# A change to a kernel

A Trainium2 kernel in raw Bass. Each change is traced through the code before it is run; then its result is given, and at the end why.

## The inputs

The reference program's inputs, by name, type and shape:

~~~text
x: float32 [16, 64, 512]
ctx_4096: float32 [16, 64, 512]
pos_BxS2: int32 [16, 64]
mask_BxSxS2_ik0: int32 [16, 64, 64]
L0_attn_mask: int32 [512, 512]
L0_attn_weight: float32 [512, 512]
L0_attn_bias: float32 [512]
L0_xattn_Wq: float32 [512, 4096]
L0_xattn_Wk: float32 [512, 1024]
L0_xattn_Wv: float32 [512, 1024]
L0_xattn_Wo: float32 [4096, 512]
L0_ffn_A: float32 [4, 16, 512]
L0_ffn_B: float32 [4, 512, 16]
L0_ffn_Wr: float32 [4, 512]
~~~

## The kernel

This version passes the check below. Parts that the changes do not touch are left out, as marked.

~~~python
from contextlib import ExitStack
import numpy as np
import concourse.bass as bass
from concourse import mybir
F32 = mybir.dt.float32
F32R = mybir.dt.float32r
I32 = mybir.dt.int32
ALU = mybir.AluOpType
ACT = mybir.ActivationFunctionType
AX = mybir.AxisListType
P = 128
HALF = P // 2
BANK = 512
HEADS, KV_HEADS, HEAD_DIM = 32, 8, 128
GROUP = HEADS // KV_HEADS
MAX_POS = 512
THETA = 10000.0
SPARSE_BLOCK = 32
EXPERTS, RANK = 4, 16
ER = EXPERTS * RANK
LORA_SCALE = 16.0 / 4.0
# ... lines 22 to 26 left out
C_IOTA = C_BLOCKS + P
C_TRIL = C_IOTA + MAX_POS // P
C_END = C_TRIL + EXPERTS * EXPERTS
# ... lines 30 to 43 left out
def decoder_layer(nc, x, ctx_in, pos, smask, w_mask, w_attn, bias, wq, wk, wv, wo, lora_a, lora_b, w_router,
                  consts, out):
    B, S, E = x.shape
    TOK = B * S
    TILES = TOK // P
    CH = E // P
    UTOK = BANK
    UTILES = UTOK // P
    UB = UTOK // S
    PAIRS = KV_HEADS // 2
    PW = 2 * HEAD_DIM
    HW = GROUP * HEAD_DIM
    UNITS = TOK // UTOK
# ... lines 57 to 61 left out
    pos_row = pos.rearrange("b s -> (b s)")
    v_dram = nc.dram_tensor("v_scratch", (2, KV_HEADS, P, TILES, HEAD_DIM), F32, kind="Internal").ap()
    with ExitStack() as stack:
        def sb(name, shape, dt=F32):
            return stack.enter_context(nc.sbuf_tensor(name, shape, dt))
        def sem(name):
            return stack.enter_context(nc.semaphore(name))
        bank = [stack.enter_context(nc.psum_tensor(f"bank{i}", [P, BANK], F32)) for i in range(8)]
# ... lines 70 to 78 stand in the diff
        xnT_hi = sb("xnT_hi", [P, CH, TOK], F32R)
        xnT_lo = sb("xnT_lo", [P, CH, TOK], F32R)
        xacc = sb("xacc", [P, TILES, E])
# ... lines 82 to 94 left out
        wv_hi, wv_lo = (m[:, half:2 * half].rearrange("p (c n) -> p c n", c=CH) for m in (mid_hi, mid_lo))
        extra_hi, extra_lo = (m[:, half:half + BANK] for m in (mid_hi, mid_lo))
        oT_hi, oT_lo = (m[:, :].rearrange("p (h t) -> p h t", h=GROUP) for m in (mid_hi, mid_lo))
        raw = sb("raw", [P, TILES, E])
# ... lines 99 to 106 stand in the diff
        wv_raw = q_mem[:, CH * PW:2 * CH * PW].rearrange("p (c n) -> p c n", c=CH)
        q_rot = q_mem[:, :].rearrange("p (hp b h q) -> p hp b h q", hp=2, b=UB, h=2)
        k_rot = sb("k_rot", [P, KV_HEADS, TOK])
        w_rows = k_rot[:, 4:6, :].rearrange("p a (b n) -> p (a b) n", n=E)
        m_rows = k_rot[:, 6:8, :].rearrange("p a (b n) -> p (a b) n", n=E)
        ffn = k_rot[:, 0:6, :].rearrange("p a (b n) -> p (a b) n", n=E)
        ffn_norm, ffn_xT, ffn_out = ffn[:, 0:4, :], ffn[:, 4:8, :], ffn[:, 8:12, :]
        gated = k_rot[:, 6, 0:2 * ER].rearrange("p (i n) -> p i n", i=2)
        rope_tmp = sb("rope_tmp", [P, 4, UTOK])
        swapped, cos_part = rope_tmp[:, 0:2, :], rope_tmp[:, 2:4, :]
        pos_f = rope_tmp[:, 0:2, :].rearrange("p a b -> p (a b)")
        pos_i = rope_tmp[:, 2:4, :].rearrange("p a b -> p (a b)").bitcast(I32)
# ... lines 119 to 124 stand in the diff
        xn1T_hi, xn1T_lo = late[:, 8 * BANK:9 * BANK], late[:, 9 * BANK:10 * BANK]
# ... lines 126 to 129 left out
        arT = sb("arT", [P, CH, ER + EXPERTS])
        bT = sb("bT", [ER, E])
        stats = sb("stats", [P, 2, 6])
        mean_var = sb("mean_var", [P, 2, 2])
        var_eps = sb("var_eps", [P, 2, 1])
        rstd = sb("rstd", [P, 2, 1])
        minus_half = sb("minus_half", [P, 1])
# ... lines 137 to 142 left out
        logit = sb("logit", [P, 2, EXPERTS])
        cmp_gt = sb("cmp_gt", [P, 2, EXPERTS, EXPERTS])
        cmp_eq = sb("cmp_eq", [P, 2, EXPERTS, EXPERTS])
        g_rank = sb("g_rank", [P, 2, EXPERTS])
        g_exp = sb("g_exp", [P, 2, EXPERTS])
        g_sel = sb("g_sel", [P, 2, EXPERTS])
# ... lines 149 to 155 stand in the diff
        d_x = [sem(f"d_x{i}") for i in range(TILES)]
        d_wk, d_wv, d_wq, d_wo, d_v = (sem(n) for n in ("d_wk", "d_wv", "d_wq", "d_wo", "d_v"))
        d_vhi = [sem(f"d_vhi{i}") for i in range(2)]
        d_vlo = [sem(f"d_vlo{i}") for i in range(2)]
        d_out = sem("d_out")
        qk_filled, qk_act, qk_dve = sem("qk_filled"), sem("qk_act"), sem("qk_dve")
        block_filled, block_copied = sem("block_filled"), sem("block_copied")
        v_filled, v_act, v_dve = sem("v_filled"), sem("v_act"), sem("v_dve")
        tr_filled, tr_act, tr_dve = sem("tr_filled"), sem("tr_act"), sem("tr_dve")
        wo_filled, x_added = sem("wo_filled"), sem("x_added")
        scores_ready, pT_ready, p_hi, p_lo = sem("scores_ready"), sem("pT_ready"), sem("p_hi"), sem("p_lo")
        o_filled, o_hi, o_lo = sem("o_filled"), sem("o_hi"), sem("o_lo")
        wk_hi_done, wk_split, wv_hi_done, wv_split = (sem(n) for n in ("wk_hi_done", "wk_split", "wv_hi_done", "wv_split"))
# ... lines 169 to 174 stand in the diff
        rope_sin, rotated = sem("rope_sin"), sem("rotated")
        capped, maxed, shift_done, exp_done, summed, inverted, probs_ready = (sem(n) for n in (
            "capped", "maxed", "shift_done", "exp_done", "summed", "inverted", "probs_ready"))
        f_mg, f_logit, f_max, f_cmp, f_centred, f_exp, f_rank, f_chosen, f_sum, f_inv, f_scale, f_gated, f_gT, f_gT_copied, f_y, f_out = (
# ... lines 179 to 189 stand in the diff
        LAST = KV_HEADS * UNITS - 1
        def norm1_index(p):
            return 0 if isinstance(p, int) and p == 0 else 2 * p - 1
# ... lines 193 to 213 left out
        def _(sp):
            def load_ctx(n):
                sp.dma_start(raw[:, n, :], ctx_rows[n * P:(n + 1) * P, :]).then_inc(d_ctx[n], 16)
            def load_x(n):
                sp.dma_start(xacc[:, n, :], x_rows[n * P:(n + 1) * P, :]).then_inc(d_x[n], 16)
            def load_pair(dst, src, p, done):
                sp.dma_start(dst, src.rearrange("(c k) n -> k c n", k=P)[:, :, bass.ds(p * PW, PW)]).then_inc(done, 16)
            def load_wq(g):
                sp.dma_start(wq_raw, wq.rearrange("(c k) n -> k c n", k=P)[:, :, bass.ds(g * HW, HW)]).then_inc(d_wq, 16)
# ... lines 223 to 234 stand in the diff
            load_pair(wk_raw, wk, 0, d_wk)
            load_x(0)
            load_x(1)
            sp.dma_start(w_rows, w_attn.rearrange("(c p) k -> p c k", p=P)).then_inc(d_w, 16)
            sp.wait_ge(tr_filled, TILES)
# ... lines 240 to 250 stand in the diff
                    sp.dma_start(
                        v_dram[part, bass.ds(2 * p, 2), :, 2 * v:2 * v + 2, :].rearrange("g p t d -> p g (t d)"),
# ... lines 253 to 259 stand in the diff
                load_pair(wk_raw, wk, p + 1, d_wk)
# ... lines 261 to 286 left out
            def load_v(g, first=False):
# ... lines 288 to 294 left out
                sp.dma_start(v_low.bitcast(F32), v_dram[1, bass.ds(g, 1)].rearrange("o k t d -> (o k) t d")).then_inc(d_v, 16)
            for n in range(2):
# ... lines 297 to 302 stand in the diff
                sp.wait_ge(wq_split, CH * (g + 1))
                load_wq(g + 1)
                sp.wait_ge(wo_split, GROUP * (g + 1))
# ... lines 306 to 314 left out
        def _(pe):
            def mm3(dst, lhs, rhs, first, last):
                pe.matmul(dst, lhs[0], rhs[0], start=first, stop=False)
                pe.matmul(dst, lhs[0], rhs[1], start=False, stop=False)
                return pe.matmul(dst, lhs[1], rhs[0], start=False, stop=last)
            def transpose_tile(dst, rows, n=CH):
# ... lines 321 to 333 stand in the diff
            pe.wait_ge(d_ident, 16)
            for n in range(TILES):
                pe.wait_ge(d_ctx[n], 16)
                if n >= 6:
# ... lines 338 to 345 stand in the diff
                pe.wait_ge(hot_done, (t + 1) * (MAX_POS // P))
# ... lines 347 to 351 left out
            pe.wait_ge(blocks_reduced, 1)
# ... lines 353 to 376 stand in the diff
                col = slice(h * HEAD_DIM, (h + 1) * HEAD_DIM)
                for c in range(CH):
                    m = mm3(QK[t][:, :], (wk_hi[:, c, col], wk_lo[:, c, col]),
# ... lines 380 to 384 left out
            def project_k0(n):
                project_k_tile(0, n // 2, n % 2)
            def transpose_norm(p, second):
# ... lines 388 to 398 stand in the diff
                    m = mm3(WO[j][:, :], (hi[:, cols], lo[:, cols]),
                            (wT_hi[:, c, :], wT_lo[:, c, :]), c == 0, c == CH - 1)
# ... lines 401 to 405 left out
            project_k0(1)
            transpose_w(0)
            transpose_w(1)
# ... lines 409 to 423 stand in the diff
                linear(p, 0)
                project_v(p, 3)
                linear(p, 1)
                pe.wait_ge(wk_split, p + 1)
# ... lines 428 to 434 stand in the diff
            project_v(PAIRS - 1, 2)
            project_v(PAIRS - 1, 3)
# ... lines 437 to 451 left out
            def next_q(g, t, h, chunks=range(CH)):
# ... lines 453 to 459 stand in the diff
                    pe.wait_ge(rotated, QK_Q + GROUP * u + 2 * hp + 2)
# ... lines 461 to 465 left out
            def transpose_probs(u):
                for hp in range(2):
                    pe.wait_ge(probs_ready, 2 * u + hp + 1)
                    transpose_tile(SC[hp], probs[:, hp, :]).then_inc(pT_ready, 1)
            def times_v(g, u, t):
                pe.wait_ge(d_v, 16 * 5 * g + 16 * 5)
                pe.wait_ge(p_lo, 4 * u + 4)
                for r in range(2):
                    banks = (TR, SC)[r]
                    for full in (True, False):
                        for i in range(2):
                            for par in range(2):
                                bp = 2 * r + i
                                cols = slice(bp * P, (bp + 1) * P)
                                dst = banks[par][:, i * 256:(i + 1) * 256]
                                tile = t * UTILES + bp
                                if full:
                                    m = pe.matmul(dst, v_twice[:, 2 * tile + par, :], pT[:, par, :, cols],
                                                  start=(i == 0), stop=False, skip_group_check=True)
                                else:
                                    m = pe.matmul(dst, v_low[row_half(par), tile, :], pT[row_half(par), par, :, cols],
                                                  start=False, stop=(i == 1), skip_group_check=True)
                    m.then_inc(o_filled, 1)
# ... lines 489 to 513 left out
            for h in range(GROUP):
                if h < 2:
                    pe.wait_ge(qk_dve, QK_Q - 1 + h)
                else:
# ... lines 518 to 543 stand in the diff
                                      ffn_xT[:, n % UTILES, c * P:(c + 1) * P],
                                      arT[:, c, :], start=(c == 0), stop=(c == CH - 1))
# ... lines 546 to 563 stand in the diff
            output_tile(KV_HEADS - 1, LAST - 1, 0)
            output_tile(KV_HEADS - 1, LAST - 1, 1)
            pe.wait_ge(o_lo, 4 * (LAST - 1) + 4)
# ... lines 567 to 580 stand in the diff
            last_out(2)
            ffn_turn(1)
            ffn_up(2)
            ffn_transpose(2)
            ffn_up(3)
# ... lines 586 to 597 stand in the diff
            def copy(dst, src):
                return act.activation(dst, src, ACT.Copy)
            def tok_tile(m, n):
                return m[:, :, bass.ds(n * P, P)]
            def bank_chunks(b):
                return b[:, :].rearrange("p (c t) -> p c t", c=CH)
# ... lines 604 to 609 left out
            def v_hi_part(p, v):
                act.wait_ge(v_filled, 4 * p + v + 1)
                if not isinstance(p, int) or 2 * p + v // 2 > 0:
                    act.wait_ge(d_vhi[v % 2], 16 * (2 * p + v // 2))
                copy(v_stage(v, 0).bitcast(F32R), v_bank(v)).then_inc(v_act, 1)
            for n in range(TILES):
# ... lines 616 to 622 stand in the diff
            act.wait_ge(d_wk, 16)
            copy(wk_hi, wk_raw).then_inc(wk_hi_done, 1)
            v_hi_part(0, 1)
            for t in range(UNITS):
# ... lines 627 to 629 left out
                copy(cosT[HALF:P, tok], QK[t][0:HALF, :]).then_inc(qk_act, 1)
            act.wait_ge(block_filled, 1)
            copy(block_on[:, :, :].rearrange("p c b -> p (c b)"), WO[0][:, 0:CH * (E // SPARSE_BLOCK)]).then_inc(block_copied, 1)
            v_hi_part(0, 2)
# ... lines 634 to 645 stand in the diff
                if j and hi is xn1T_hi:
                    act.wait_ge(wo_filled, 2 * p + 1)
                copy(hi, TR[j][:, :]).then_inc(tr_act, 1)
# ... lines 649 to 659 left out
            def round_wv(p):
                act.wait_ge(d_wv, 16 * p + 16)
                copy(wv_hi, wv_raw).then_inc(wv_hi_done, 1)
            round_wv(1)
            swap_halves((QK_K, 0), QK[0])
            swap_halves((QK_K, 1), QK[1])
            weight_hi(0)
            weight_hi(1)
# ... lines 668 to 680 stand in the diff
                v_hi_part(p, 2)
                first_norm_hi(p, 1)
                v_hi_part(p, 3)
# ... lines 684 to 735 left out
            round_wq(0)
# ... lines 737 to 764 stand in the diff
            ffn_copy_gT(1)
            ffn_copy_xT(2)
            ffn_exp(2)
# ... lines 768 to 774 stand in the diff
                return dve.tensor_tensor(dst, a, b, op)
            def tok_tile(m, n):
                return m[:, :, bass.ds(n * P, P)]
            def bank_chunks(b):
                return b[:, :].rearrange("p (c t) -> p c t", c=CH)
            def by_batch(a):
                return a.rearrange("p (b k) -> p b k", k=S)
            def lo_part(dst_lo, value, hi):
# ... lines 783 to 804 stand in the diff
                return norm1[:, j, :]
            def norm2_of(j):
                return norm2[:, j, :]
            def first_norm(p):
                layernorm_pair(norm1_index(p), x_rows_of(p), norm1_of)
            def v_lo_part(p, v):
                dve.wait_ge(v_act, 4 * p + v + 1)
                if not isinstance(p, int) or 2 * p + v // 2 > 0:
                    dve.wait_ge(d_vlo[v % 2], 16 * (2 * p + v // 2))
                tt(v_stage(v, 1).bitcast(F32R), v_bank(v), v_stage(v, 0), ALU.subtract).then_inc(v_dve, 1)
            def ctx_lo(n):
# ... lines 816 to 832 stand in the diff
                for c in range(MAX_POS // P):
                    limit, op = {0: (0.0, ALU.max), MAX_POS // P - 1: (float(MAX_POS - 1), ALU.min)}.get(c, (None, None))
                    number = con[:, C_IOTA + c:C_IOTA + c + 1]
                    dst, src = onehot[t][:, c, :], pos_f[:, t * UTOK:(t + 1) * UTOK]
                    if limit is None:
                        dve.tensor_scalar(dst, src, number, None, ALU.is_equal).then_inc(hot_done, 1)
# ... lines 839 to 850 left out
            for t in range(UNITS):
                dve.wait_ge(qk_act, t + 1)
                tok = slice(t * UTOK, (t + 1) * UTOK)
                dve.tensor_scalar(sinT[0:HALF, tok], QK[t][HALF:P, :], -1.0, None, ALU.mult).then_inc(rotated, 1)
                dve.tensor_copy(sinT[HALF:P, tok], QK[t][HALF:P, :]).then_inc(qk_dve, 1)
            dve.wait_ge(block_copied, 1)
            dve.tensor_scalar(block_sum[:, :, :], block_on[:, :, :], 0.0, None, ALU.is_gt).then_inc(blocks_flagged, 1)
            v_lo_part(0, 2)
# ... lines 859 to 865 stand in the diff
                tok = slice(t * UTOK, (t + 1) * UTOK)
                dve.wait_ge(rotated, use[0] + use[1] - 1)
                dve.wait_ge(qk_act, use[0] + use[1] + 1)
                tt(cos_part[:, b, :], src[:, :], cosT[:, tok], ALU.mult).then_inc(qk_dve, 1)
                tt(swapped[:, b, :], swapped[:, b, :], sinT[:, tok], ALU.mult).then_inc(rope_sin, 1)
                dve.wait_ge(rope_sin, n + 1)
                tt(dst, by_batch(cos_part[:, b, :]), by_batch(swapped[:, b, :]), ALU.add).then_inc(rotated, 1)
            def rope_k(p, h, t):
                dst = k_rot[:, bass.ds(2 * p + h, 1), t * UTOK:(t + 1) * UTOK].rearrange("p o k -> p (o k)")
                rope((QK_K + 4 * p, 2 * h + t), QK[t], by_batch(dst), t)
            def first_norm_lo(p, j):
                dve.wait_ge(tr_act, TR_SETUP + 4 * p + j + 1)
                hi, lo = linear_x(p, j)
                lo_part(lo, TR[j][:, :], hi).then_inc(tr_dve, 1)
# ... lines 880 to 883 left out
            def add_linear(p, j):
                rows = x_rows_of(p)(j)
                dve.wait_ge(biased, 2 * p + j + 1)
                dve.wait_ge(wo_filled, 2 * p + j + 1)
                tt(rows, rows, WO[j][:, :], ALU.add).then_inc(x_added, 1)
            def second_norm(p):
# ... lines 890 to 919 stand in the diff
                add_linear(p, 1)
                second_norm(p)
                rope_k(p, 0, 0)
# ... lines 923 to 981 left out
            def add_output(u, t, i, src):
                dve.wait_ge(wo_filled, TILES + UTILES * u + i + 1)
                rows = xacc[:, t * UTILES + i, :]
                tt(rows, rows, src[:, :], ALU.add).then_inc(x_added, 1)
# ... lines 986 to 1011 left out
                unit(g, 1)
# ... lines 1013 to 1109 stand in the diff
            def add_bias(p):
                for j in range(2):
                    pool.wait_ge(ln_out, 2 * norm1_index(p) + j + 1)
# ... lines 1113 to 1119 stand in the diff
            inverse_std(norm1_index(0))
# ... lines 1121 to 1123 left out
            pool.tensor_tensor(w_blocks, w_blocks, block_sum[:, :, :].rearrange("p c b -> p (c b)").unsqueeze(2)
                               .broadcast_to([P, CH * (E // SPARSE_BLOCK), SPARSE_BLOCK]), ALU.mult).then_inc(w_masked, 1)
# ... lines 1126 to 1142 left out
            def split_wo(g):
                for h in range(GROUP):
                    pool.wait_ge(wo_hi_done, GROUP * g + h + 1)
                    lo_part(wo_lo[:, h, :], wo_raw[:, h, :], wo_hi[:, h, :]).then_inc(wo_split, 1)
            split_wq(0)
            inverse_std(norm2_index(PAIRS - 1))
            with pool.Fori(0, KV_HEADS - 1) as g:
# ... lines 1150 to 1157 stand in the diff
    import concourse.bacc as bacc
# ... lines 1159 to 1171 left out
~~~

## The check

Each version is built for the chip and then run in the instruction-level simulator with its race detector on. The run must end, and the outputs must be finite and agree with the reference within bounds. A version can fail by a data race, a semaphore race, a deadlock, NaN or inf, wrong values, a read of memory that it has not written, or a refusal by the build. The simulator fills memory that was never written with NaN and refuses most reads of bytes that still belong to an earlier tile. The race detector takes semaphore waits and drains, with what follows from them, as order. Queue order serves between TensorE's matmuls and transposes, except in the row-tile case below; on another engine it does not order a compute instruction's write after an earlier compute instruction's read, whatever the distance. It also counts as data races, when nothing orders them, two engines on one PSUM bank and 32-partition quadrant, reads included; two matmuls from different row tiles of one tiling mode into one bank and quadrant; and two Pool instructions in which different Q7 cores both read or both write the same 16 partitions, the cores being counted from each operand's start partition. A wait on an engine's compute instruction covers its earlier compute instructions. Most reads of SBUF or PSUM bytes last written under another tensor's name are refused, padding included.

## Change 1, to the kernel above

~~~diff
--- before.py
+++ after.py
@@ -70,9 +70,12 @@
         QK, SC, TR, WO = bank[0:2], bank[2:4], bank[4:6], bank[6:8]
         RING = [*QK, *WO]
         CTX_T = [*TR, *QK, *WO, *TR]
+        W_T = [*TR, *WO]
+        SMALL_T = [WO[0], QK[1]]
         LAST_OUT = [*TR, *SC]
+        GROUPS = [*([2 * k, 2 * k + 1] for k in range(TILES // 2 - 1)), [TILES - 2], [TILES - 1]]
         FFN_X = QK
-        FFN_MG = [WO[0], WO[0], WO[0], WO[1]]
+        FFN_MG = [WO[0], WO[0], WO[0], WO[1], WO[0]]
         FFN_Y = [WO[1], WO[1], WO[1], WO[1], *TR, *SC]
         con = sb("con", [P, C_END])
         ident = con[:, C_IDENT:C_BLOCKS]
@@ -99,8 +102,6 @@
         wq_raw, wo_raw = raw[:, 0:CH, :], raw[:, CH:2 * CH, :]
         norm1, norm2 = raw[:, 0:2, :], raw[:, CH:CH + 2, :]
         bias_bc = raw[:, CH + 2, :]
-        ar_rows = raw[0:ER + EXPERTS, 2, :]
-        b_rows = raw[:, 3, 0:CH * ER].rearrange("p (c r) -> p c r", c=CH)
         gmT = raw[0:ER, CH + 3, 0:2 * P]
         q_mem = sb("q_mem", [P, GROUP * UTOK])
         wk_raw = q_mem[:, 0:CH * PW].rearrange("p (c n) -> p c n", c=CH)
@@ -119,6 +120,8 @@
         onehot = [m[:, :, UTOK:TOK] for m in (xnT_hi, xnT_lo)]
         soft = sb("soft", [P, 4, BANK])
         shifted, probs = soft[:, 0:2, :], soft[:, 2:4, :]
+        ar_rows = soft[0:ER + EXPERTS, 2, :]
+        b_rows = soft[:, 3, 0:CH * ER].rearrange("p (c r) -> p c r", c=CH)
         late = sb("late", [P, 10 * BANK], F32R)
         wT_hi, wT_lo = (late[:, n * CH * E:(n + 1) * CH * E].rearrange("p (c n) -> p c n", c=CH) for n in range(2))
         table = cap[:, :, :].rearrange("p b k -> p (b k)")[:, 0:BANK]
@@ -149,7 +152,7 @@
         g_max = sb("g_max", [P, 2])
         g_sum = sb("g_sum", [P, 2])
         g_inv = sb("g_inv", [P, 2])
-        g_scale = sb("g_scale", [P, TILES // 2, 2])
+        g_scale = sb("g_scale", [P, TILES])
         d_ident, d_con, d_pos, d_mask, d_w, d_bias, d_cap, d_small = (sem(n) for n in (
             "d_ident", "d_con", "d_pos", "d_mask", "d_w", "d_bias", "d_cap", "d_small"))
         d_ctx = [sem(f"d_ctx{i}") for i in range(TILES)]
@@ -169,6 +172,8 @@
         wq_hi_done, wq_split, wo_hi_done, wo_split = (sem(n) for n in ("wq_hi_done", "wq_split", "wo_hi_done", "wo_split"))
         pos_step, hot_done, const_set, cap_step = sem("pos_step"), sem("hot_done"), sem("const_set"), sem("cap_step")
         table_hi_done, table_split = sem("table_hi_done"), sem("table_split")
+        small_turned, small_copied = sem("small_turned"), sem("small_copied")
+        wv0_hi_done, wv0_split = sem("wv0_hi_done"), sem("wv0_split")
         blocks_reduced, blocks_flagged, w_masked = sem("blocks_reduced"), sem("blocks_flagged"), sem("w_masked")
         ln_stats, ln_aggr, ln_var, ln_rstd, ln_out = (sem(n) for n in ("ln_stats", "ln_aggr", "ln_var", "ln_rstd", "ln_out"))
         biased = sem("biased")
@@ -179,11 +184,8 @@
             sem(n) for n in ("f_mg", "f_logit", "f_max", "f_cmp", "f_centred", "f_exp", "f_rank", "f_chosen",
                              "f_sum", "f_inv", "f_scale", "f_gated", "f_gT", "f_gT_copied", "f_y", "f_out"))
         TR_W = TILES
-        TR_AR = TR_W + CH
-        TR_B = TR_AR + 1
-        TR_SETUP = TR_B + 1
+        TR_SETUP = TR_W + CH
         TR_STAGE1 = TR_SETUP + 4 * PAIRS
-        LO_SETUP = TILES + CH
         QK_K = UNITS
         QK_Q = QK_K + KV_HEADS * UNITS
         ADDED_1 = TILES
@@ -223,12 +225,10 @@
             def load_wo(g):
                 sp.dma_start(wo_raw, wo[bass.ds(g * HW, HW), :].rearrange("(h d) n -> d h n", d=P)).then_inc(d_wo, 16)
             sp.dma_start(ident, consts[:, C_IDENT:C_BLOCKS]).then_inc(d_ident, 16)
-            for n in range(4):
-                load_ctx(n)
-            sp.dma_start(pos_i, pos_row.unsqueeze(0).broadcast_to([P, TOK])).then_inc(d_pos, 16)
-            for n in range(4, TILES):
+            for n in range(TILES):
                 load_ctx(n)
             load_pair(wv_raw, wv, 0, d_wv)
+            sp.dma_start(pos_i, pos_row.unsqueeze(0).broadcast_to([P, TOK])).then_inc(d_pos, 16)
             sp.dma_start(con[:, C_BLOCKS:C_END], consts[:, C_BLOCKS:C_END]).then_inc(d_con, 16)
             sp.dma_start(table, consts[:, C_END:C_ALL]).then_inc(d_con, 16)
             sp.dma_start(m_rows.bitcast(I32), w_mask.rearrange("(c p) k -> p c k", p=P)).then_inc(d_mask, 16)
@@ -240,11 +240,6 @@
             sp.dma_start(bias_bc, bias.unsqueeze(0).broadcast_to([P, E])).then_inc(d_bias, 16)
             load_x(2)
             load_x(3)
-            sp.dma_start(ar_rows[0:ER, :], lora_a.rearrange("e r k -> (e r) k")).then_inc(d_small, 16)
-            sp.dma_start(ar_rows[ER:ER + EXPERTS, :], w_router).then_inc(d_small, 16)
-            for c in range(CH):
-                sp.dma_start(b_rows[:, c, :].rearrange("p (e r) -> p e r", e=EXPERTS),
-                             lora_b[:, c * P:(c + 1) * P, :].rearrange("e p r -> p e r")).then_inc(d_small, 16)
             def store_v(p, v):
                 for part, done in enumerate((d_vhi, d_vlo)):
                     sp.wait_ge((v_act, v_dve)[part], 4 * p + v + 1)
@@ -253,7 +248,10 @@
                         soft[:, 2 * (v % 2) + part, :].rearrange("p (g n) -> p g n", g=2),
                     ).then_inc(done[v % 2], 16)
             def next_wv(p):
-                sp.wait_ge(wv_split, p + 1)
+                if isinstance(p, int) and p == 0:
+                    sp.wait_ge(wv0_split, CH)
+                else:
+                    sp.wait_ge(wv_split, p)
                 load_pair(wv_raw, wv, p + 1, d_wv)
             def next_wk(p):
                 sp.wait_ge(wk_split, p + 1)
@@ -297,6 +295,11 @@
                 sp.wait_ge(d_vhi[n], 32 * PAIRS)
                 sp.wait_ge(d_vlo[n], 32 * PAIRS)
             load_v(0, True)
+            sp.dma_start(ar_rows[0:ER, :], lora_a.rearrange("e r k -> (e r) k")).then_inc(d_small, 16)
+            sp.dma_start(ar_rows[ER:ER + EXPERTS, :], w_router).then_inc(d_small, 16)
+            for c in range(CH):
+                sp.dma_start(b_rows[:, c, :].rearrange("p (e r) -> p e r", e=EXPERTS),
+                             lora_b[:, c * P:(c + 1) * P, :].rearrange("e p r -> p e r")).then_inc(d_small, 16)
             sp.wait_ge(tr_filled, TR_STAGE1)
             load_wo(0)
             def stage2(g):
@@ -321,13 +324,15 @@
                 for c in range(n):
                     t = pe.transpose(dst[:, c * P:(c + 1) * P], rows[:, c * P:(c + 1) * P], ident)
                 return t
-            def project_v(p, v):
+            def project_v(p, v, first=False):
                 if not isinstance(p, int) or 4 * p + v >= 2:
                     pe.wait_ge(v_dve, 4 * p + v - 1)
                 for j in range(2):
                     tile = 2 * v + j
                     tok = slice(tile * P, (tile + 1) * P)
                     for c in range(CH):
+                        if first and j == 0:
+                            pe.wait_ge(wv0_split, c + 1)
                         m = mm3(SC[v % 2][:, j * PW:(j + 1) * PW], (ctxT_hi[:, c, tok], ctxT_lo[:, c, tok]),
                                 (wv_hi[:, c, :], wv_lo[:, c, :]), c == 0, c == CH - 1)
                 m.then_inc(v_filled, 1)
@@ -338,8 +343,7 @@
                     pe.wait_ge(tr_dve, n - 5)
                 transpose_tile(CTX_T[n], raw[:, n, :]).then_inc(tr_filled, 1)
             pe.wait_ge(tr_dve, TILES)
-            pe.wait_ge(wv_split, 1)
-            project_v(0, 0)
+            project_v(0, 0, first=True)
             project_v(0, 1)
             pe.wait_ge(table_split, 1)
             for t in range(UNITS):
@@ -353,24 +357,20 @@
             pe.matmul(WO[0][:, 0:CH * (E // SPARSE_BLOCK)], con[:, C_BLOCKS:C_IOTA],
                       block_sum[:, :, :].rearrange("p c b -> p (c b)"), start=True, stop=True).then_inc(block_filled, 1)
             def transpose_w(c):
-                n = TR_W + c
                 pe.wait_ge(w_masked, 1)
-                if c >= 2:
-                    pe.wait_ge(tr_dve, n - 1)
                 for r in range(CH):
-                    m = pe.transpose(TR[n % 2][:, r * P:(r + 1) * P], w_rows[:, r, c * P:(c + 1) * P], ident)
+                    m = pe.transpose(W_T[c][:, r * P:(r + 1) * P], w_rows[:, r, c * P:(c + 1) * P], ident)
                 m.then_inc(tr_filled, 1)
             def transpose_small():
                 pe.wait_ge(d_small, 16 * (2 + CH))
-                pe.wait_ge(tr_dve, LO_SETUP - 1)
+                pe.wait_ge(qk_dve, QK_Q + GROUP - 1)
                 for c in range(CH):
-                    m = pe.transpose(TR[TR_AR % 2][:, c * P:c * P + ER + EXPERTS], ar_rows[:, c * P:(c + 1) * P],
+                    m = pe.transpose(SMALL_T[0][:, c * P:c * P + ER + EXPERTS], ar_rows[:, c * P:(c + 1) * P],
                                      con[0:ER + EXPERTS, 0:ER + EXPERTS])
-                m.then_inc(tr_filled, 1)
-                pe.wait_ge(tr_dve, LO_SETUP)
+                m.then_inc(small_turned, 1)
                 for c in range(CH):
-                    m = pe.transpose(TR[TR_B % 2][0:ER, c * P:(c + 1) * P], b_rows[:, c, :], ident)
-                m.then_inc(tr_filled, 1)
+                    m = pe.transpose(SMALL_T[1][0:ER, c * P:(c + 1) * P], b_rows[:, c, :], ident)
+                m.then_inc(small_turned, 1)
             def project_k_tile(p, h, t):
                 pe.wait_ge(qk_dve, QK_K + 4 * p + 2 * h + t - 1)
                 tok = slice(t * UTOK, (t + 1) * UTOK)
@@ -388,11 +388,10 @@
                 for j in range(2):
                     k = 4 * p + 2 * second + j
                     pe.wait_ge(ln_out, 2 * (norm2_index(p) if second else norm1_index(p)) + j + 1)
-                    pe.wait_ge(tr_act, TR_SETUP + k - 1)
-                    pe.wait_ge(tr_dve, LO_SETUP + k - 1)
+                    pe.wait_ge(tr_dve, TR_W + j + 1 if isinstance(k, int) and k < 2 else TR_SETUP + k - 1)
                     transpose_tile(TR[j], (norm2 if second else norm1)[:, j, :]).then_inc(tr_filled, 1)
             def linear(p, j):
-                pe.wait_ge(tr_dve, LO_SETUP + 4 * p + j + 1)
+                pe.wait_ge(tr_dve, TR_SETUP + 4 * p + j + 1)
                 hi, lo = linear_x(p, j)
                 for c in range(CH):
                     cols = slice(c * P, (c + 1) * P)
@@ -409,15 +408,14 @@
             project_k0(2)
             transpose_w(2)
             transpose_w(3)
-            transpose_small()
             transpose_norm(0, 0)
-            pe.wait_ge(wv_split, 2)
+            pe.wait_ge(wv_split, 1)
+            project_v(1, 0)
             linear(0, 0)
-            project_v(1, 0)
+            project_k0(3)
             linear(0, 1)
-            project_k0(3)
+            project_v(1, 1)
             transpose_norm(0, 1)
-            project_v(1, 1)
             with pe.Fori(1, PAIRS - 1) as p:
                 transpose_norm(p, 0)
                 project_v(p, 2)
@@ -428,7 +426,7 @@
                 project_k(p, 0)
                 transpose_norm(p, 1)
                 project_k(p, 1)
-                pe.wait_ge(wv_split, p + 2)
+                pe.wait_ge(wv_split, p + 1)
                 project_v(p + 1, 0)
                 project_v(p + 1, 1)
             transpose_norm(PAIRS - 1, 0)
@@ -453,7 +451,9 @@
                 if chunks[0] == 0:
                     pe.wait_ge(x_added, ADDED_1 + UTILES * (2 * g + t) + h - 3)
                 if t == 0 and h == 0 and chunks[0] == 0:
-                    pe.wait_ge(tr_dve, LO_SETUP + 4 * PAIRS)
+                    pe.wait_ge(tr_dve, TR_SETUP + 4 * PAIRS)
+                if t == 0 and h == 1 and chunks[0] == 0:
+                    pe.wait_ge(small_copied, 2)
                 project_q(1 - t, h, chunks, CH * (g + 1) if t else None)
             def scores(g, u, t):
                 for hp in range(2):
@@ -518,26 +518,25 @@
                     pe.wait_ge(x_added, ADDED_1 - 3 + h)
                 project_q(0, h, new_wq=0)
             transpose_norm(PAIRS - 1, 1)
+            transpose_small()
             with pe.Fori(0, KV_HEADS - 1) as g:
                 unit(g, 0)
                 unit(g, 1)
             attend(KV_HEADS - 1, 0)
             def ffn_transpose(k):
-                for j in range(2):
-                    n = 2 * k + j
+                for n in GROUPS[k]:
                     pe.wait_ge(ln_out, 4 * PAIRS + n + 1)
                     if n >= 2:
                         pe.wait_ge(tr_act, TR_STAGE1 + n - 1)
-                    transpose_tile(FFN_X[j], ffn_norm[:, n % UTILES, :]).then_inc(tr_filled, 1)
+                    transpose_tile(FFN_X[n % 2], ffn_norm[:, n % UTILES, :]).then_inc(tr_filled, 1)
             def ffn_down(k):
                 if k == 0:
                     pe.wait_ge(x_added, ADDED_1 + UTILES * LAST - 1)
                 elif k == 3:
                     pe.wait_ge(f_out, UTILES)
                 else:
-                    pe.wait_ge(f_gT_copied, k)
-                for j in range(2):
-                    n = 2 * k + j
+                    pe.wait_ge(f_gT_copied, min(k, 3))
+                for j, n in enumerate(GROUPS[k]):
                     pe.wait_ge(tr_act, TR_STAGE1 + n + 1)
                     for c in range(CH):
                         m = pe.matmul(FFN_MG[k][:, j * P:j * P + ER + EXPERTS],
@@ -546,18 +545,19 @@
                 m.then_inc(f_mg, 1)
             def ffn_turn(k):
                 pe.wait_ge(f_gated, k + 1)
-                for j in range(2):
+                for j in range(len(GROUPS[k])):
                     m = pe.transpose(FFN_MG[k][0:ER, (2 + j) * P:(3 + j) * P], gated[:, j, :], ident)
                 m.then_inc(f_gT, 1)
             def ffn_up(n):
-                pe.wait_ge(f_gT_copied, n // 2 + 1)
+                k = next(k for k, group in enumerate(GROUPS) if n in group)
+                pe.wait_ge(f_gT_copied, k + 1)
                 if n == 0:
                     pe.wait_ge(x_added, ADDED_1 + UTILES * LAST)
                 elif n < UTILES:
                     pe.wait_ge(f_out, n)
                 else:
                     pe.wait_ge(x_added, ADDED_1 + UTILES * LAST + n - UTILES + 1)
-                j = n % 2
+                j = n - GROUPS[k][0]
                 pe.matmul(FFN_Y[n][:, :], gmT[:, j * P:(j + 1) * P], bT[:, :], start=True, stop=True).then_inc(f_y, 1)
             def last_out(i):
                 project_out(LAST, i, LAST_OUT[i])
@@ -567,14 +567,14 @@
             scores(KV_HEADS - 1, LAST, 1)
             output_tile(KV_HEADS - 1, LAST - 1, 2)
             output_tile(KV_HEADS - 1, LAST - 1, 3)
+            transpose_probs(LAST)
             ffn_transpose(0)
-            transpose_probs(LAST)
+            times_v(KV_HEADS - 1, LAST, 1)
             ffn_down(0)
-            times_v(KV_HEADS - 1, LAST, 1)
+            last_out(0)
             ffn_turn(0)
-            last_out(0)
+            last_out(1)
             ffn_up(0)
-            last_out(1)
             ffn_transpose(1)
             ffn_up(1)
             ffn_down(1)
@@ -586,12 +586,15 @@
             ffn_down(2)
             last_out(3)
             ffn_turn(2)
+            ffn_transpose(3)
             ffn_up(4)
+            ffn_down(3)
             ffn_up(5)
-            ffn_transpose(3)
-            ffn_down(3)
+            ffn_transpose(4)
+            ffn_down(4)
             ffn_turn(3)
             ffn_up(6)
+            ffn_turn(4)
             ffn_up(7)
         @block.scalar
         def _(act):
@@ -616,7 +619,8 @@
                 act.wait_ge(tr_filled, n + 1)
                 copy(tok_tile(ctxT_hi, n), bank_chunks(CTX_T[n])).then_inc(tr_act, 1)
             act.wait_ge(d_wv, 16)
-            copy(wv_hi, wv_raw).then_inc(wv_hi_done, 1)
+            for c in range(CH):
+                copy(wv_hi[:, c, :], wv_raw[:, c, :]).then_inc(wv0_hi_done, 1)
             act.wait_ge(d_con, 32)
             copy(table_hi, table).then_inc(table_hi_done, 1)
             v_hi_part(0, 0)
@@ -634,12 +638,12 @@
             v_hi_part(0, 3)
             def weight_hi(c):
                 act.wait_ge(tr_filled, TR_W + c + 1)
-                copy(wT_hi[:, c, :], TR[(TR_W + c) % 2][:, :]).then_inc(tr_act, 1)
+                copy(wT_hi[:, c, :], W_T[c][:, :]).then_inc(tr_act, 1)
             def small_weights():
-                act.wait_ge(tr_filled, TR_AR + 1)
-                copy(arT[:, :, :], bank_chunks(TR[TR_AR % 2])[:, :, 0:ER + EXPERTS]).then_inc(tr_act, 1)
-                act.wait_ge(tr_filled, TR_B + 1)
-                copy(bT[:, :], TR[TR_B % 2][0:ER, :]).then_inc(tr_act, 1)
+                act.wait_ge(small_turned, 1)
+                copy(arT[:, :, :], bank_chunks(SMALL_T[0])[:, :, 0:ER + EXPERTS]).then_inc(small_copied, 1)
+                act.wait_ge(small_turned, 2)
+                copy(bT[:, :], SMALL_T[1][0:ER, :]).then_inc(small_copied, 1)
             def first_norm_hi(p, j):
                 act.wait_ge(tr_filled, TR_SETUP + 4 * p + j + 1)
                 hi = linear_x(p, j)[0]
@@ -668,13 +672,12 @@
             swap_halves((QK_K, 2), QK[0])
             weight_hi(2)
             weight_hi(3)
-            small_weights()
             first_norm_hi(0, 0)
+            v_hi_part(1, 0)
             first_norm_hi(0, 1)
-            v_hi_part(1, 0)
             swap_halves((QK_K, 3), QK[1])
+            v_hi_part(1, 1)
             second_norm_hi(0)
-            v_hi_part(1, 1)
             with act.Fori(1, PAIRS - 1) as p:
                 first_norm_hi(p, 0)
                 round_wk(p)
@@ -737,28 +740,30 @@
             for h in range(GROUP):
                 swap_q(0, h)
             second_norm_hi(PAIRS - 1)
+            small_weights()
             with act.Fori(0, KV_HEADS - 1) as g:
                 unit(g, 0)
                 unit(g, 1)
             unit(KV_HEADS - 1, 0, more=False)
             def ffn_copy_xT(k):
-                for j in range(2):
-                    n = 2 * k + j
+                for n in GROUPS[k]:
                     act.wait_ge(tr_filled, TR_STAGE1 + n + 1)
-                    copy(ffn_xT[:, n % UTILES, :], FFN_X[j][:, :]).then_inc(tr_act, 1)
+                    copy(ffn_xT[:, n % UTILES, :], FFN_X[n % 2][:, :]).then_inc(tr_act, 1)
             def ffn_exp(k):
+                m = len(GROUPS[k])
                 act.wait_ge(f_centred, k + 1)
-                act.activation(g_exp[:, :, :], g_exp[:, :, :], ACT.Exp).then_inc(f_exp, 1)
+                act.activation(g_exp[:, 0:m, :], g_exp[:, 0:m, :], ACT.Exp).then_inc(f_exp, 1)
             def ffn_copy_gT(k):
+                m = len(GROUPS[k])
                 act.wait_ge(f_gT, k + 1)
-                copy(gmT, FFN_MG[k][0:ER, 2 * P:4 * P]).then_inc(f_gT_copied, 1)
+                copy(gmT[:, 0:m * P], FFN_MG[k][0:ER, 2 * P:(2 + m) * P]).then_inc(f_gT_copied, 1)
             exponentials(LAST)
-            ffn_copy_xT(0)
             probs_hi(LAST, 0)
             probs_hi(LAST, 1)
-            ffn_exp(0)
+            ffn_copy_xT(0)
             output_hi(LAST, 0)
             output_hi(LAST, 1)
+            ffn_exp(0)
             ffn_copy_gT(0)
             ffn_copy_xT(1)
             ffn_exp(1)
@@ -768,7 +773,10 @@
             ffn_copy_gT(2)
             ffn_copy_xT(3)
             ffn_exp(3)
+            ffn_copy_xT(4)
             ffn_copy_gT(3)
+            ffn_exp(4)
+            ffn_copy_gT(4)
         @block.vector
         def _(dve):
             def tt(dst, a, b, op):
@@ -783,22 +791,25 @@
                 return tt(dst_lo, value, hi.bitcast(F32), ALU.subtract)
             def carry_wait():
                 dve.memset(tick[:, :], 0.0)
-            def layernorm_pair(pair, rows, dst):
-                n = 2 * pair
+            def layernorm_stats(n, m, rows):
                 carry_wait()
-                for j in range(2):
+                for j in range(m):
                     dve.bn_stats(stats[:, j, :], rows(j)).then_inc(ln_stats, 1)
-                dve.wait_ge(ln_stats, n + 2)
+                dve.wait_ge(ln_stats, n + m)
                 carry_wait()
-                for j in range(2):
+                for j in range(m):
                     dve.bn_aggr(mean_var[:, j, :], stats[:, j, :]).then_inc(ln_aggr, 1)
-                for j in range(2):
+                for j in range(m):
                     dve.wait_ge(ln_aggr, n + j + 1)
                     dve.tensor_scalar(var_eps[:, j, :], mean_var[:, j, 1:2], EPS, None, ALU.add).then_inc(ln_var, 1)
-                for j in range(2):
+            def layernorm_apply(n, m, rows, dst):
+                for j in range(m):
                     dve.wait_ge(ln_rstd, n + j + 1)
                     dve.tensor_scalar(dst(j), rows(j), mean_var[:, j, 0:1], rstd[:, j, :],
                                       ALU.subtract, ALU.mult).then_inc(ln_out, 1)
+            def layernorm_pair(pair, rows, dst):
+                layernorm_stats(2 * pair, 2, rows)
+                layernorm_apply(2 * pair, 2, rows, dst)
             def x_rows_of(p):
                 return lambda j: xacc[:, bass.ds(2 * p + j, 1), :].rearrange("p o e -> p (o e)")
             def norm1_of(j):
@@ -816,17 +827,15 @@
                 dve.wait_ge(tr_act, n + 1)
                 lo_part(tok_tile(ctxT_lo, n), bank_chunks(CTX_T[n]), tok_tile(ctxT_hi, n)).then_inc(tr_dve, 1)
             dve.memset(minus_half[:, :], -0.5).then_inc(const_set, 1)
-            for n in range(4):
+            for n in range(TILES):
                 ctx_lo(n)
+            for c in range(CH):
+                dve.wait_ge(wv0_hi_done, c + 1)
+                lo_part(wv_lo[:, c, :], wv_raw[:, c, :], wv_hi[:, c, :]).then_inc(wv0_split, 1)
             dve.wait_ge(d_pos, 16)
             dve.tensor_scalar(pos_f, pos_i, 0.0, float(MAX_POS), ALU.is_lt, ALU.mult).then_inc(pos_step, 1)
-            ctx_lo(4)
             dve.wait_ge(pos_step, 1)
             tt(pos_f, pos_f, pos_i, ALU.add).then_inc(pos_step, 1)
-            for n in range(5, TILES):
-                ctx_lo(n)
-            dve.wait_ge(wv_hi_done, 1)
-            lo_part(wv_lo, wv_raw, wv_hi).then_inc(wv_split, 1)
             dve.wait_ge(d_con, 32)
             dve.wait_ge(pos_step, 2)
             for t in range(UNITS):
@@ -859,7 +868,7 @@
             v_lo_part(0, 3)
             def weight_lo(c):
                 dve.wait_ge(tr_act, TR_W + c + 1)
-                lo_part(wT_lo[:, c, :], TR[(TR_W + c) % 2][:, :], wT_hi[:, c, :]).then_inc(tr_dve, 1)
+                lo_part(wT_lo[:, c, :], W_T[c][:, :], wT_hi[:, c, :]).then_inc(tr_dve, 1)
             def rope(use, src, dst, t):
                 b = use_parity(use)
                 n = use[0] + use[1] - QK_K
@@ -890,30 +899,32 @@
                 dve.wait_ge(x_added, 2 * p + 2)
                 layernorm_pair(norm2_index(p), x_rows_of(p), norm2_of)
             rope_k(0, 0, 0)
-            rope_k(0, 0, 1)
             weight_lo(0)
             weight_lo(1)
+            rope_k(0, 0, 1)
+            weight_lo(2)
+            weight_lo(3)
+            rope_k(0, 1, 0)
+            first_norm_lo(0, 0)
+            v_lo_part(1, 0)
             dve.wait_ge(d_x[2], 16)
             dve.wait_ge(d_x[3], 16)
-            rope_k(0, 1, 0)
-            weight_lo(2)
-            weight_lo(3)
-            first_norm_lo(0, 0)
+            dve.wait_ge(tr_filled, TR_SETUP + 2)
+            first_norm(1)
             first_norm_lo(0, 1)
             add_linear(0, 0)
-            first_norm(1)
-            v_lo_part(1, 0)
             add_linear(0, 1)
             second_norm(0)
             rope_k(0, 1, 1)
+            v_lo_part(1, 1)
             second_norm_lo(0)
-            v_lo_part(1, 1)
             for n in range(4, TILES):
                 dve.wait_ge(d_x[n], 16)
             with dve.Fori(1, PAIRS - 1) as p:
                 first_norm_lo(p, 0)
+                dve.wait_ge(tr_filled, TR_SETUP + 4 * p + 2)
+                first_norm(p + 1)
                 v_lo_part(p, 2)
-                first_norm(p + 1)
                 first_norm_lo(p, 1)
                 add_linear(p, 0)
                 v_lo_part(p, 3)
@@ -1013,97 +1024,112 @@
             attend(KV_HEADS - 1, 0)
             add_output(LAST - 1, 0, 0, RING[0])
             add_output(LAST - 1, 0, 1, RING[1])
-            def ffn_norm_pair(k):
-                layernorm_pair(2 * PAIRS + k, lambda j: xacc[:, 2 * k + j, :],
-                               lambda j: ffn_norm[:, (2 * k + j) % UTILES, :])
+            def ffn_norm_stats(k):
+                layernorm_stats(4 * PAIRS + GROUPS[k][0], len(GROUPS[k]), lambda j: xacc[:, GROUPS[k][0] + j, :])
+            def ffn_norm_apply(k):
+                n = GROUPS[k][0]
+                layernorm_apply(4 * PAIRS + n, len(GROUPS[k]), lambda j: xacc[:, n + j, :],
+                                lambda j: ffn_norm[:, (n + j) % UTILES, :])
             def ffn_gates(k):
-                inner = FFN_MG[k][:, 0:2 * P].rearrange("p (i n) -> p i n", i=2)
+                m = len(GROUPS[k])
+                inner = FFN_MG[k][:, 0:m * P].rearrange("p (i n) -> p i n", i=m)
                 def grid(a, axis):
-                    return a.unsqueeze(axis).broadcast_to([P, 2, EXPERTS, EXPERTS])
-                def spread_out(a):
-                    return a.unsqueeze(2).broadcast_to([P, 2, EXPERTS])
+                    return a.unsqueeze(axis).broadcast_to([P, m, EXPERTS, EXPERTS])
+                logits, centred, chosen, rank = (a[:, 0:m, :] for a in (logit, g_exp, g_sel, g_rank))
+                above, equal = cmp_gt[:, 0:m], cmp_eq[:, 0:m]
                 dve.wait_ge(f_mg, k + 1)
-                dve.tensor_copy(logit[:, :, :], inner[:, :, ER:ER + EXPERTS]).then_inc(f_logit, 1)
+                dve.tensor_copy(logits, inner[:, :, ER:ER + EXPERTS]).then_inc(f_logit, 1)
                 dve.wait_ge(f_logit, k + 1)
-                dve.tensor_reduce(g_max[:, :], logit[:, :, :], AX.X, ALU.max).then_inc(f_max, 1)
-                tt(cmp_eq[:, :, :, :], grid(logit[:, :, :], 2), grid(logit[:, :, :], 3), ALU.is_equal).then_inc(f_cmp, 1)
+                dve.tensor_reduce(g_max[:, 0:m], logits, AX.X, ALU.max).then_inc(f_max, 1)
+                tt(equal, grid(logits, 2), grid(logits, 3), ALU.is_equal).then_inc(f_cmp, 1)
                 dve.wait_ge(f_max, k + 1)
-                tt(g_exp[:, :, :], logit[:, :, :], spread_out(g_max[:, :]), ALU.subtract).then_inc(f_centred, 1)
-                tt(cmp_gt[:, :, :, :], grid(logit[:, :, :], 2), grid(logit[:, :, :], 3), ALU.is_gt)
+                tt(centred, logits, g_max[:, 0:m].unsqueeze(2).broadcast_to([P, m, EXPERTS]),
+                   ALU.subtract).then_inc(f_centred, 1)
+                tt(above, grid(logits, 2), grid(logits, 3), ALU.is_gt)
                 dve.wait_ge(f_cmp, 3 * k + 1)
-                tt(cmp_eq[:, :, :, :], cmp_eq[:, :, :, :],
-                   con[:, C_TRIL:C_END].rearrange("p (e f) -> p e f", e=EXPERTS).unsqueeze(1)
-                   .broadcast_to([P, 2, EXPERTS, EXPERTS]), ALU.mult).then_inc(f_cmp, 1)
+                tt(equal, equal, con[:, C_TRIL:C_END].rearrange("p (e f) -> p e f", e=EXPERTS).unsqueeze(1)
+                   .broadcast_to([P, m, EXPERTS, EXPERTS]), ALU.mult).then_inc(f_cmp, 1)
                 dve.wait_ge(f_cmp, 3 * k + 2)
-                tt(cmp_gt[:, :, :, :], cmp_gt[:, :, :, :], cmp_eq[:, :, :, :], ALU.add).then_inc(f_cmp, 1)
+                tt(above, above, equal, ALU.add).then_inc(f_cmp, 1)
                 dve.wait_ge(f_cmp, 3 * k + 3)
-                dve.tensor_reduce(g_rank[:, :, :], cmp_gt[:, :, :, :], AX.X, ALU.add).then_inc(f_rank, 1)
+                dve.tensor_reduce(rank, above, AX.X, ALU.add).then_inc(f_rank, 1)
                 dve.wait_ge(f_exp, k + 1)
                 dve.wait_ge(f_rank, k + 1)
-                dve.scalar_tensor_tensor(out=g_sel[:, :, :], in0=g_rank[:, :, :], scalar=1.5, in1=g_exp[:, :, :],
+                dve.scalar_tensor_tensor(out=chosen, in0=rank, scalar=1.5, in1=centred,
                                          op0=ALU.is_lt, op1=ALU.mult).then_inc(f_chosen, 1)
                 dve.wait_ge(f_chosen, k + 1)
                 if k:
                     dve.wait_ge(f_gT, k)
-                tt(gated.rearrange("p i (e r) -> p i e r", e=EXPERTS),
+                tt(gated[:, 0:m].rearrange("p i (e r) -> p i e r", e=EXPERTS),
                    inner[:, :, 0:ER].rearrange("p i (e r) -> p i e r", e=EXPERTS),
-                   g_sel[:, :, :].unsqueeze(3).broadcast_to([P, 2, EXPERTS, RANK]), ALU.mult).then_inc(f_gated, 1)
-                dve.tensor_reduce(g_sum[:, :], g_sel[:, :, :], AX.X, ALU.add).then_inc(f_sum, 1)
+                   chosen.unsqueeze(3).broadcast_to([P, m, EXPERTS, RANK]), ALU.mult).then_inc(f_gated, 1)
+                dve.tensor_reduce(g_sum[:, 0:m], chosen, AX.X, ALU.add).then_inc(f_sum, 1)
                 dve.wait_ge(f_sum, k + 1)
-                dve.reciprocal(g_inv[:, :], g_sum[:, :]).then_inc(f_inv, 1)
+                dve.reciprocal(g_inv[:, 0:m], g_sum[:, 0:m]).then_inc(f_inv, 1)
                 dve.wait_ge(f_inv, k + 1)
-                dve.tensor_scalar(g_scale[:, k, :], g_inv[:, :], LORA_SCALE, None, ALU.mult).then_inc(f_scale, 1)
+                n = GROUPS[k][0]
+                dve.tensor_scalar(g_scale[:, n:n + m], g_inv[:, 0:m], LORA_SCALE, None, ALU.mult).then_inc(f_scale, 1)
             def ffn_result(n):
-                k, j = n // 2, n % 2
+                k = next(k for k, group in enumerate(GROUPS) if n in group)
                 dve.wait_ge(f_y, n + 1)
                 dve.wait_ge(f_scale, k + 1)
                 if n >= UTILES:
                     dve.wait_ge(d_out, 16 * UTILES)
-                dve.scalar_tensor_tensor(out=ffn_out[:, n % UTILES, :], in0=FFN_Y[n][:, :], scalar=g_scale[:, k, j:j + 1],
+                dve.scalar_tensor_tensor(out=ffn_out[:, n % UTILES, :], in0=FFN_Y[n][:, :], scalar=g_scale[:, n:n + 1],
                                          in1=xacc[:, n, :], op0=ALU.mult, op1=ALU.add).then_inc(f_out, 1)
             def add_last(i):
                 add_output(LAST, 1, i, LAST_OUT[i])
             dve.wait_ge(x_added, ADDED_1 + UTILES * (LAST - 1) + 2)
+            ffn_norm_stats(0)
             shifted_scores(LAST, 1)
-            ffn_norm_pair(0)
             normalise(LAST, 0)
             normalise(LAST, 1)
             add_output(LAST - 1, 0, 2, RING[2])
-            add_output(LAST - 1, 0, 3, RING[3])
+            ffn_norm_apply(0)
             probs_lo(LAST, 0)
             probs_lo(LAST, 1)
-            ffn_gates(0)
+            add_output(LAST - 1, 0, 3, RING[3])
+            dve.wait_ge(x_added, ADDED_1 + UTILES * LAST)
+            ffn_norm_stats(1)
             output_lo(LAST, 0)
             output_lo(LAST, 1)
-            dve.wait_ge(x_added, ADDED_1 + UTILES * LAST)
-            ffn_norm_pair(1)
+            ffn_gates(0)
+            ffn_norm_apply(1)
+            add_last(0)
             ffn_result(0)
-            add_last(0)
             add_last(1)
             dve.wait_ge(x_added, ADDED_1 + UTILES * LAST + 2)
-            ffn_norm_pair(2)
+            ffn_norm_stats(2)
+            ffn_norm_apply(2)
             ffn_result(1)
             ffn_gates(1)
             add_last(2)
+            dve.wait_ge(x_added, ADDED_1 + UTILES * LAST + 3)
+            ffn_norm_stats(3)
+            ffn_norm_apply(3)
             ffn_result(2)
             ffn_result(3)
             ffn_gates(2)
             add_last(3)
             dve.wait_ge(x_added, ADDED_1 + UTILES * LAST + 4)
-            ffn_norm_pair(3)
+            ffn_norm_stats(4)
+            ffn_norm_apply(4)
             ffn_result(4)
+            ffn_gates(3)
             ffn_result(5)
-            ffn_gates(3)
+            ffn_gates(4)
             ffn_result(6)
             ffn_result(7)
         @block.gpsimd
         def _(pool):
             def lo_part(dst_lo, value, hi):
                 return pool.tensor_tensor(dst_lo, value, hi.bitcast(F32), ALU.subtract)
+            def inverse_std_tiles(n, m):
+                for j in range(m):
+                    pool.wait_ge(ln_var, n + j + 1)
+                    pool.tensor_tensor(rstd[:, j, :], var_eps[:, j, :], minus_half[:, :], ALU.pow).then_inc(ln_rstd, 1)
             def inverse_std(pair):
-                for j in range(2):
-                    pool.wait_ge(ln_var, 2 * pair + j + 1)
-                    pool.tensor_tensor(rstd[:, j, :], var_eps[:, j, :], minus_half[:, :], ALU.pow).then_inc(ln_rstd, 1)
+                inverse_std_tiles(2 * pair, 2)
             def split_wk(p):
                 pool.wait_ge(wk_hi_done, p + 1)
                 lo_part(wk_lo, wk_raw, wk_hi).then_inc(wk_split, 1)
@@ -1113,7 +1139,7 @@
                     rows = xacc[:, bass.ds(2 * p + j, 1), :].rearrange("p o e -> p (o e)")
                     pool.tensor_tensor(rows, rows, bias_bc, ALU.add).then_inc(biased, 1)
             def split_wv(p):
-                pool.wait_ge(wv_hi_done, p + 1)
+                pool.wait_ge(wv_hi_done, p)
                 lo_part(wv_lo, wv_raw, wv_hi).then_inc(wv_split, 1)
             split_wk(0)
             pool.wait_ge(const_set, 1)
@@ -1150,8 +1176,8 @@
                 split_wo(g)
                 split_wq(g + 1)
             split_wo(KV_HEADS - 1)
-            for k in range(TILES // 2):
-                inverse_std(2 * PAIRS + k)
+            for group in GROUPS:
+                inverse_std_tiles(4 * PAIRS + group[0], len(group))
 INPUTS = ["x", "ctx_4096", "pos_BxS2", "mask_BxSxS2_ik0", "L0_attn_mask", "L0_attn_weight", "L0_attn_bias",
           "L0_xattn_Wq", "L0_xattn_Wk", "L0_xattn_Wv", "L0_xattn_Wo", "L0_ffn_A", "L0_ffn_B", "L0_ffn_Wr"]
 def kernel(**inputs):
~~~

### Trace

1. The hunks in order.
 - Bank lists `W_T`, `SMALL_T`; `GROUPS`; a fifth `FFN_MG`.
 - `ar_rows`, `b_rows` move from `raw` to `soft[:, 2]`, `soft[:, 3]`; `g_scale` is [P, TILES].
 - New semaphores `small_turned`, `small_copied`, `wv0_hi_done`, `wv0_split`; `TR_SETUP` becomes 12, `LO_SETUP` goes.
 - SP: `pos_i` and small loads later; `next_wv` counts shift.
 - PE: first V projection per chunk; `transpose_w` over four banks; `transpose_small` after the last norm; stage-one and FFN reorder.
 - ACT, DVE and Pool: matching reorder, LayerNorm split into stats and apply, five FFN groups.

2. Transpose counters. `tr_filled`, `tr_act` and `tr_dve` now each reach 8 context + 4 weights = 12 = `TR_SETUP`, since the small transposes count on `small_turned`. After four pairs all three reach 28 = `TR_STAGE1`, so `next_q`'s `TR_SETUP + 4 * PAIRS` is attainable. `transpose_norm(0,0)` waits `tr_dve` 9 and 10, the `weight_lo(j)` reads of `TR[j]`. For k=2 it waits 13, `first_norm_lo(0,0)`; for k=4 it waits 15, the first `second_norm_lo` of pair 0. The removed `tr_act` wait follows from DVE's own `tr_act` wait in the printed lo helper. The counts agree.

3. Could `transpose_w(2)`, writing WO[0], meet the block matmul's reader? It waits `w_masked`; the mask multiply reads `block_sum`, which DVE flags after `block_copied`, ACT's read of WO[0]. Context tiles 4 and 5 in WO are covered by `tr_dve` 8. `linear(0,0)` rewrites WO[0] only at `tr_dve` 13, past `weight_lo(2)` at 11; `linear(0,1)` waits 14. Ordered.

4. First wv pair. ACT increments `wv0_hi_done` per chunk, DVE `wv0_split` per chunk, PE waits `c + 1` for the first j. `next_wv(0)` waits 4 before overwriting `wv_raw`. ACT's `round_wv(1)` overwrites `wv_hi` after `v_hi_part(0, 3)`, hence after `v_filled` 4. Pool's `split_wv(1)` waits `wv_hi_done` 1 and brings `wv_split` to 1, which PE awaits before `project_v(1, 0)`; in the loop at p=1 PE waits 2, the second Pool split. `next_wv(1)` waits 1. Consistent through p=2.

5. Can the stage-one reorder lock? DVE now does `v_lo_part(1, 0)` before `first_norm(1)`. That needs `project_v(1, 0)`, so Pool's `split_wv(1)`. If Pool placed `inverse_std` for pair index 1 ahead of it, a cycle would form. The Pool lines are left out, but the old code settles it: there `first_norm(1)` followed `add_linear(0, 0)`, which needed `linear(0, 0)`, which followed `pe.wait_ge(wv_split, 2)`, the same Pool split. So the split precedes, and so does `add_bias(0)`. `project_k0(3)` waits `qk_dve` QK_K+2, reached by `rope_k(0,0,1)` ahead of any need of it. ACT's possible `wo_filled` 1 wait at j=1 follows `linear(0,0)`, which needs only j=0. No cycle.

6. `first_norm(1)` overwrites `norm1` while PE may still read it? `dve.wait_ge(tr_filled, TR_SETUP + 2)` is 14, both transposes of pair 0; in the loop p=1 gives 18. Closed.

7. Small weights in `soft`. SP issues the loads after `d_vhi[n]` and `d_vlo[n]` reach `32 * PAIRS`, so stores have finished, and the lo store itself waited `v_dve`, which covers DVE's read of the hi slot. The name stays `soft`. PE waits `d_small` 96, all six DMAs. Next writes to slots 2 and 3 are `probs`, depending on scores, which PE issues in `unit` after `transpose_small`; the score increment covers the transposes, TensorE completing in order by the Trainium skill (TensorE page).

8. Banks of the small transposes. `qk_dve >= QK_Q + 3` covers rope of h=0,1,2, that is QK[0], QK[1], WO[0] in `RING`; each rope waits ACT's swap on `qk_act` first. `add_linear` on WO[0] was awaited by `x_added` 7 before h=2. ACT copies both banks; PE's `next_q` at t=0, h=1 waits `small_copied` 2 before QK[1], and h=2 for WO[0] is later. ACT's queue reaches `small_weights` after the last `second_norm_hi`, which PE feeds first. SP's small loads precede the wait for 28, and nothing up to 28 waits for them.

9. LayerNorm split. Group starts 0,2,4,6,7 give counters 16+n, consecutive in DVE and Pool. Would `bn_aggr` overwrite `mean_var` under an earlier apply? Each stats(k+1) follows apply(k), and its `ln_stats` wait covers earlier DVE instructions. `rstd` is rewritten by Pool after `ln_var`, later still. Tiles: stats(3) waits `x_added` +3 (tile 6), stats(4) +4 (tile 7).

10. FFN banks and slots. Group 4 reuses WO[0] at `f_gT_copied` 3, group 2's copy; group 3 uses WO[1] at `f_out` 4. `ffn_norm` slot 2 (n=6) is rewritten after gates(1), whose `f_mg` 2 follows the n=2 transpose; slot 3 likewise. `ffn_xT` slot 3 (n=7) is written after `f_gT` 2, past down(1). `gmT`: copy 3 waits turn(3), after up(5); copy 4 waits turn(4), after up(6). `gated` at k=4 waits `f_gT` 4. QK for n=6 waits `tr_act` 33, n=7 waits 34, the copies of tiles 4 and 5.

11. Liveness of the end. down(3) needs `copy_xT(3)`, after `copy_gT(2)` from turn(2), already issued. gates(3) gets exp(3); then ACT does `copy_xT(4)`, needing transpose(4), needing apply(4), which precedes result(4). up(5) frees result(5), gates(4) needs down(4), then exp(4) after `copy_gT(3)` from turn(3). turn(4) follows up(6); up(7) waits copy 5. Earlier: `last_out(0)` before `ffn_turn(0)` needs output_lo, which now precedes gates(0). Its o_lo wait is left out, yet the old DVE order put gates(0) before output_lo, so turn(0) never supplied that order and `project_out` must hold it.

12. Shapes: m=1 gives [P,1,4,4] grids; `gmT[:, 0:128]` from columns 256:384; `g_scale[:, n:n + 1]` is a [P,1] scalar written under `f_scale` k+1. All legal for their engines.

13. No fault stands. The riskiest access is the small transposes into WO[0] and QK[1], closed by the `qk_dve` wait and `small_copied`. Left-out lines, such as any remaining use of `LO_SETUP`, keep some doubt. The forecast is a pass.

Verdict before the run: it passes the check (chance of passing: 80 in 100).

### Result

The version passed the check.

## Why change 1 passed

A near version failed with a data race:

~~~text
RaceCondition: Single-core race (core 0)
WRITE(raw) without proper synchronization with prior op READ(raw) which is PE instruction #302, but this WRITE is only synchronized with PE instructions through #301.
Prior Instruction I-650 :  PE Matmult wait:S[tr_dve]>=R[PE_tmp_647] out=[dt.float32@bank5_set:[[512, 128], [1, 128]]] in=[dt.float32@con_set:[[276, 128], [1, 128]], dt.float32@raw_set+512:[[4096, 128], [1, 128]]] start_tensor_calc=True stop_tensor_calc=True is_transpose=True tile_size=(128, 128) tile_position=(0, 0) 
[cut]
~~~

From that version to this one:

~~~diff
--- before.py
+++ after.py
@@ -910,4 +910,5 @@
             dve.wait_ge(d_x[2], 16)
             dve.wait_ge(d_x[3], 16)
+            dve.wait_ge(tr_filled, TR_SETUP + 2)
             first_norm(1)
             first_norm_lo(0, 1)
@@ -922,4 +923,5 @@
             with dve.Fori(1, PAIRS - 1) as p:
                 first_norm_lo(p, 0)
+                dve.wait_ge(tr_filled, TR_SETUP + 4 * p + 2)
                 first_norm(p + 1)
                 v_lo_part(p, 2)
~~~

The change moves `first_norm(p + 1)` earlier on DVE. It writes `norm1`, a view of `raw[:, 0:2, :]`, which PE's `transpose_norm(p, 0)` reads. Before, `first_norm(1)` followed `add_linear(0, 0)`, whose `wo_filled` wait came after both transposed tiles; in the loop, `v_lo_part(p, 2)` stood in front, and `project_v(p, 2)` follows `transpose_norm(p, 0)` on PE.

Now only `first_norm_lo(p, 0)` stands in front in the loop. Through `tr_act` and `tr_filled` it covers tile j=0 alone. `dve.wait_ge(tr_filled, TR_SETUP + 4 * p + 2)` covers j=1: 18 at p=1, 22 at p=2.

The near version lacks just this wait and its prologue twin. Its message names a read of `raw_set+512` into `bank5`, that is `raw[:, 1, :]` into `TR[1]`, tile j=1, first chunk; the write is ordered only through #301, likely the last transpose of j=0. The register in its wait points to the loop. The writer is unnamed; likely it is the j=1 apply of `first_norm(p + 1)`. In the prologue `v_lo_part(1, 0)` already follows `project_v(1, 0)`, so 14 there looks redundant. The deciding rule, an order made by semaphore waits, comes from the check and the message.

On a chip. No chip run of this version is shown, and a pass in the simulator leaves that open.

The trace in hindsight. The forecast was right. Step 6 decided it: it names the overwrite of `norm1` and closes it with 14 and 18, both recounted correctly. Step 13 ranks the small transposes as the riskiest access; the near version's run shows that the one in step 6 is the one that breaks when its line is missing. Step 5 tests the prologue for a cycle, but not the loop's earlier `first_norm(p + 1)`. Step 5 (Pool order) and step 11 (`project_out`'s wait) rest on left-out lines, inferred from the old order; the pass settles both, and the doubt about a leftover `LO_SETUP`, for the simulator.

To carry over. When a write to a shared buffer moves ahead of other work on its engine, list which waits in the passed-over instructions ordered it after each reader, tile by tile, in the loop as well as in the prologue.
